# A change to a kernel

A Trainium2 kernel in raw Bass. Each change is traced through the code before it is run; then its result is given, and at the end why.

## The inputs

From the reference program:

~~~python
kernel_name = 'mk_seq_postln_d2_jaxref_r8_b3adc5'
~~~

The reference program's inputs, by name, type and shape:

~~~text
L0_attn_x: float32 [4, 1024, 128]
L0_attn_W_in: float32 [512, 128]
L0_attn_conv_w: float32 [256, 1, 4]
L0_attn_conv_b: float32 [256]
L0_attn_W_x: float32 [33, 256]
L0_attn_W_dt: float32 [256, 1]
L0_attn_b_dt: float32 [256]
L0_attn_A_log: float32 [256, 16]
L0_attn_D_param: float32 [256]
L0_attn_W_out: float32 [128, 256]
L0_ffn_gate_w: float32 [16, 128]
L0_ffn_w_gate_up: float32 [16, 128, 128]
L0_ffn_w_down: float32 [16, 64, 128]
L0_ffn_shared_w_gate: float32 [352, 128]
L0_ffn_shared_w_up: float32 [352, 128]
L0_ffn_shared_w_down: float32 [128, 352]
L0_ffn_shared_gate_w: float32 [1, 128]
L1_attn_W_ih: float32 [80, 128]
L1_attn_W_hh: float32 [80, 20]
L1_attn_b_ih: float32 [80]
L1_attn_b_hh: float32 [80]
L1_attn_W_mu: float32 [3, 20]
L1_attn_b_mu: float32 [3]
L1_attn_W_sig: float32 [1, 20]
L1_attn_b_sig: float32 [1]
L1_ffn_router_w: float32 [4, 128, 4]
L1_ffn_router_b: float32 [4, 4]
L1_ffn_ln_g: float32 [4, 4, 128]
L1_ffn_ln_b: float32 [4, 4, 128]
L1_ffn_w1: float32 [4, 4, 128, 512]
L1_ffn_b1: float32 [4, 4, 512]
L1_ffn_w2: float32 [4, 4, 512, 128]
L1_ffn_b2: float32 [4, 4, 128]
~~~

## The kernel

This version passes the check below. Parts that the changes do not touch are left out, as marked.

~~~python
from contextlib import ExitStack
import concourse.bass as bass
from concourse import mybir
F32 = mybir.dt.float32
BF16 = mybir.dt.bfloat16
ALU = mybir.AluOpType
ACT = mybir.ActivationFunctionType
P = 128
B, T, D = 4, 1024, 128
TAPS = 4
DI, S = 256, 16
NB = DI // P
HALF = 512
NH = T // HALF
CH = 128
NCH = T // CH
CT = B * CH
E0, F0, SH = 16, 64, 352
SB = -(-SH // P)
U0 = E0 * F0 // P + SB
PE_ = 20
L, E1, F1 = 4, 4, 512
FB = F1 // P
EPS = 1e-5
NEVER = -3.0e38
RING = 8
ROWS = 3
def program(nc, A, out):
    with ExitStack() as ctx:
        def sem(name):
            return ctx.enter_context(nc.semaphore(name))
        body(nc, A, ctx, sem, out)
def body(nc, A, ctx, sem, out):
    def sbuf(name, shape, dt=F32):
        return ctx.enter_context(nc.sbuf_tensor(name, shape, dt))
    def psum(name, shape, dt=F32):
        return ctx.enter_context(nc.psum_tensor(name, shape, dt))
    PAD = TAPS - 1
    NS = NB * S
# ... lines 40 to 45 left out
    b_dt = sbuf("b_dt", [P, NB])
    a_neg = sbuf("a_neg", [P, NB, S])
    d_par = sbuf("d_par", [P, NB])
    w_out = sbuf("w_out", [P, NB, P])
# ... lines 50 to 53 left out
    ssm = sbuf("ssm", [2 * S + 1, CT])
    delta = sbuf("delta", [P, NB, B, CH])
    du = sbuf("du", [P, NB, CT])
    y = sbuf("y", [P, NB, CT])
    weighed = sbuf("weighed", [P, 2, CT])
    t_abs, t_inc = y, weighed
    rows = sbuf("rows", [P, ROWS, 2, CT])
    decay = sbuf("decay", [P, RING, B, CH])
    drive = sbuf("drive", [P, 2, B, CH])
    state = sbuf("state", [P, 2, B, CH])
    kc = sbuf("kc", [P, NB, S, B])
    carry = sbuf("carry", [P, NB, S, B])
    rows_dram = nc.dram_tensor("rows_dram", [2, 2, S, CT], F32, kind="Internal").ap()
    comb0_dram = nc.dram_tensor("comb0_dram", [2, E0, CT], F32, kind="Internal").ap()
    comb1_dram = nc.dram_tensor("comb1_dram", [2, E1, CT], F32, kind="Internal").ap()
    w1_dram = nc.dram_tensor("w1_dram", [L * E1, P, F1], F32, kind="Internal").ap()
    ones = sbuf("ones", [P, 1])
    scratch = sbuf("scratch", [P, 1])
    mean_w = sbuf("mean_w", [P, P])
    minus_half = sbuf("minus_half", [P, B])
    w_router0 = sbuf("w_router0", [P, E0])
    w_gate = sbuf("w_gate", [P, U0, P])
# ... lines 76 to 150 left out
    result = sbuf("result", [P, CT])
    p_turn = [psum(f"p_turn{k}", [P, CT]) for k in range(2)]
    p_hid = psum("p_hid", [P, 2, CT])
    p_acc1 = psum("p_acc1", [P, CT])
    p_misc1 = psum("p_misc1", [P, CT])
    p_gate = psum("p_gate", [P, CT])
    p_up = psum("p_up", [P, CT])
    gate_bank = lambda i: p_turn[i % 2].rearrange("p (b t) -> p b t", b=B)
    acc0_bank = lambda q: p_turn[q % 2]
    class Norm:
        def __init__(self, name, misc, small, centred, square):
# ... lines 162 to 173 left out
            self.out_done = sem(name + "_out_done")
    n0 = Norm("n0", p_gate, p_up, hid0, silu)
    n1 = Norm("n1", p_misc1, p_acc1, mdrive, esig)
    m_loaded = sem("m_loaded")
    m_prep = sem("m_prep")
# ... lines 179 to 198 left out
    kc_done = sem("m_kc_done")
    y_begun = sem("m_y_begun")
    rows_loaded = [sem(f"m_rows_loaded{k}") for k in range(ROWS)]
    decay_done = sem("m_decay_done")
    driven = sem("m_driven")
    drive_done = sem("m_drive_done")
    scan_done = sem("m_scan_done")
    carried = sem("m_carried")
    weighed_done = sem("m_weighed_done")
    y_summed = sem("m_y_summed")
    gated = sem("m_gated")
# ... lines 210 to 292 left out
    NL = L + 1
    UN = E1 * FB
    tile = lambda t, j: t[:, j * P:(j + 1) * P]
    flat = lambda t: t.rearrange("p b t -> p (b t)")
    def norm_pe(nm, n, src, ready, extra=None, early=None):
        pe = nc.tensor
# ... lines 299 to 321 left out
    def norm_act(nm, n):
        yield
        nc.scalar.wait_ge(nm.centred_done, n + 1)
        nc.scalar.activation(nm.square[:, :], nm.centred[:, :], ACT.Square).then_inc(nm.square_done, 1)
        yield
        yield
        yield
        yield
# ... lines 330 to 344 left out
    def norm_pool(nm, n):
        yield
        yield
        nc.gpsimd.wait_ge(nm.var_taken, n + 1)
        nc.gpsimd.tensor_tensor(nm.rstd[:, :], nm.var[:, :], minus_half[:, :], ALU.pow).then_inc(nm.rstd_done, 1)
        yield
        yield
        yield
# ... lines 353 to 377 left out
        yield
        yield
        dve.wait_ge(s_tanh, n + 1)
        nc.vector.tensor_scalar(half[:, :, :], tanh_[:, :, :], share_of, share_of, ALU.mult, ALU.add)
        dve.wait_ge(s_step, n * 6 + 5)
        nc.vector.tensor_tensor(mask[:, :, :], left[:, :, 0:E], logit[:, :, 0:E], ALU.not_equal).then_inc(s_step, 1)
        dve.wait_ge(s_step, n * 6 + 6)
        nc.vector.tensor_tensor(comb[:, :, :], mask[:, :, :], half[:, :, :], ALU.mult).then_inc(s_comb, 1)
    def choose_act(n, arg, tanh_, s_arg, s_tanh):
        nc.scalar.wait_ge(s_arg, n + 1)
        nc.scalar.activation(tanh_[:, :, :], arg[:, :, :], ACT.Tanh).then_inc(s_tanh, 1)
    def layer0_pe(q):
        pe = nc.tensor
        if not isinstance(q, int) or q:
            pe.wait_ge(n0.out_done, 2 * q)
            pe.wait_ge(xt_ready, q)
        yield
        yield from norm_pe(n0, 2 * q, xm[:, :], (xm_done, q + 1))
        if isinstance(q, int) and q == 0:
            pe.wait_ge(loaded, 11 * 16)
        pe.wait_ge(n0.out_done, 2 * q + 1)
        for j in range(B):
            mm = nc.tensor.matmul(p_up[:, j * E0:(j + 1) * E0], tile(mid_x, j), w_router0[:, :], start=True, stop=True)
        mm.then_inc(logit_done, 1)
        yield
        nc.tensor.matmul(p_gate[:, :], w_share[:, :].to_broadcast([P, P]), mid_x[:, :], start=True, stop=True)\
            .then_inc(share_done, 1)
        for _ in range(3):
            yield
        pe.wait_ge(comb_done, q + 1)
        for j in range(B):
            mm = nc.tensor.transpose(p_up[0:E0, j * P:(j + 1) * P], comb0[:, j, :], ident[:, :])
        mm.then_inc(combT_done, 1)
        yield
        pe.wait_ge(combT_taken, q + 1)
        pe.wait_ge(share_tanh, q + 1)
        for u in range(U0):
            n = q * U0 + u
            if u:
                pe.wait_ge(act0_done, n)
            nc.tensor.matmul(p_gate[:, :], w_gate[:, u, :], mid_x[:, :], start=True, stop=True).then_inc(gate_done, 1)
            yield
            if u:
                pe.wait_ge(hid_done, n)
            nc.tensor.matmul(p_up[:, :], w_up[:, u, :], mid_x[:, :], start=True, stop=True).then_inc(up_done, 1)
            yield
            if u:
                pe.wait_ge(hidw_done, n)
                if u == 1 and q > 1:
                    pe.wait_ge(h_done, (q - 1) * CH)
                nc.tensor.matmul(acc0_bank(q)[:, :], w_down[:, u - 1, :], hid0w[:, (u - 1) % 2, :],
                                 start=(u == 1), stop=False).then_inc(down_done, 1)
            yield
        pe.wait_ge(hidw_done, (q + 1) * U0)
        nc.tensor.matmul(acc0_bank(q)[:, :], w_down[:, U0 - 1, :], hid0w[:, (U0 - 1) % 2, :],
                         start=False, stop=True).then_inc(down_done, 1)
        yield
        yield from norm_pe(n0, 2 * q + 1, res0[:, :], (n0.src_ready, q + 1))
        pe.wait_ge(n0.out_done, 2 * q + 2)
        for j in range(B):
            mm = nc.tensor.transpose(p_up[:, j * P:(j + 1) * P], tile(x2, j), ident[:, :])
        mm.then_inc(xt_done, 1)
        yield
        if q == 0:
            pe.wait_ge(loaded, 11 * 16)
        pe.wait_ge(n0.src_ready, q + 1)
        nc.tensor.matmul(gate_bank(q), w_ih[:, :], x2[:, :].rearrange("p (b t) -> p b t", b=B),
                         start=True, stop=False, skip_group_check=True).then_inc(in_gates, 1)
    def layer0_act(q):
        act = nc.scalar
        yield
        yield from norm_act(n0, 2 * q)
        yield
        act.wait_ge(share_done, q + 1)
        nc.scalar.activation(share[:, :], p_gate[:, :], ACT.Tanh, scale=0.5).then_inc(share_tanh, 1)
        yield
        choose_act(q, arg0, tanh0, arg_done, tanh_done)
        yield
        yield
        act.wait_ge(combT_done, q + 1)
        if q:
            act.wait_ge(comb_stored, 16 * q)
        nc.scalar.copy(combT0[:, :], p_up[0:E0, :]).then_inc(combT_taken, 1)
        yield
        for u in range(U0):
            n = q * U0 + u
            act.wait_ge(gate_done, n + 1)
            if u:
                act.wait_ge(act0_done, n)
            nc.scalar.activation(silu[:, :], p_gate[:, :], ACT.Tanh, scale=0.5).then_inc(silu_done, 1)
            for _ in range(3):
                yield
        yield
        yield from norm_act(n0, 2 * q + 1)
        act.wait_ge(xt_done, q + 1)
        if not isinstance(q, int) or q > 1:
            act.wait_ge(ss_done, q - 1)
        nc.scalar.copy(xtok[:, bass.ds(q, 1), :, :].rearrange("p o b d -> p (o b d)"), p_up[:, :]).then_inc(xt_ready, 1)
    def layer0_dve(q):
        dve = nc.vector
        yield
        yield from norm_dve(n0, 2 * q, xm[:, :], (xm_done, q + 1), mid_x[:, :])
        yield from choose_dve(q, E0, E0, p_up, None, logit0, left0, top0, mid0, arg0, half0, mask0, comb0, tanh0, 0.25,
                              logit_done, r_step, arg_done, tanh_done, comb_done)
        yield
# ... lines 483 to 485 left out
        def weigh(u):
            n = q * U0 + u
            if u > 1:
                dve.wait_ge(down_done, n - 1)
            dve.wait_ge(hid_done, n + 1)
            if u < E0 // 2:
                dve.wait_ge(rows0_loaded[u % 2], 32 * (q * (E0 // 4) + u // 2 + 1))
                weight = rows0[:, u % 2, :]
            else:
                dve.wait_ge(share_ready, q + 1)
                weight = share[:, :]
            nc.vector.tensor_tensor(hid0w[:, u % 2, :], hid0[:, :], weight, ALU.mult).then_inc(hidw_done, 1)
        for u in range(U0):
# ... lines 499 to 503 left out
            if u:
                dve.wait_ge(hidw_done, n)
            nc.vector.scalar_tensor_tensor(out=hid0[:, :], in0=silu[:, :], scalar=1.0, in1=p_gate[:, :],
                                           op0=ALU.add, op1=ALU.mult).then_inc(act0_done, 1)
            yield
            dve.wait_ge(act0_done, n + 1)
            dve.wait_ge(up_done, n + 1)
            nc.vector.tensor_tensor(hid0[:, :], hid0[:, :], p_up[:, :], ALU.mult).then_inc(hid_done, 1)
            yield
        weigh(U0 - 1)
        dve.wait_ge(down_done, (q + 1) * U0)
        if not isinstance(q, int) or q:
            dve.wait_ge(in_gates, q)
        nc.vector.tensor_tensor(res0[:, :], mid_x[:, :], acc0_bank(q)[:, :], ALU.add).then_inc(n0.src_ready, 1)
        yield
        yield from norm_dve(n0, 2 * q + 1, res0[:, :], (n0.src_ready, q + 1), x2[:, :])
    LAYER = UN + 7
    att_slots = lambda q: 17 + q + 1
    past = lambda q: q * (q + 1) // 2
    FOLD = 19 + 3 * U0
    def layer1_pe(q):
        pe = nc.tensor
        pe.wait_ge(h_done, (q + 1) * CH)
        if not isinstance(q, int) or q:
            pe.wait_ge(n1.out_done, q * NL)
        pe.wait_ge(dt_taken, min(q + 4, NCH) * NB)
# ... lines 530 to 536 left out
        for _ in range(4):
# ... lines 538 to 540 left out
        for i in range(q + 1):
# ... lines 542 to 549 left out
            for j in range(B):
                mm = nc.tensor.matmul(tile(p_acc1, j), tile(weights, j), xtok[:, i, j, :],
                                 start=(i == 0 and j == 0), stop=False, skip_group_check=True)
            mm.then_inc(ctx_part, 1)
            yield
        pe.wait_ge(ws_done, past(q + 1))
        for j in range(B):
            mm = nc.tensor.matmul(p_misc1[:, j:j + 1], tile(at_s[:, 1, :], j), ones[:, :], start=True, stop=True)
        mm.then_inc(ss_summed, 1)
        for _ in range(6):
            yield
        pe.wait_ge(nt_done, q + 1)
        for j in range(B):
            mm = nc.tensor.transpose(tile(p_misc1, j), ntok[:, j, :], ident[:, :])
        mm.then_inc(x3t_done, 1)
        yield
        def mean_of_two(n):
            pe.wait_ge(g_summed, n * E1 - 1)
            nc.tensor.matmul(p_misc1[:, :], mean_w[:, :], part[:, :], start=True, stop=False, skip_group_check=True)
            pe.wait_ge(g_weighted, n * E1)
            nc.tensor.matmul(p_misc1[:, :], mean_w[:, :], terms[:, (E1 - 1) % 2, :], start=False, stop=True,
                             skip_group_check=True).then_inc(n1.mean_done, 1)
        for l in range(L):
            n = q * L + l
            src = x3[:, :] if l == 0 else xl[:, l % 2, :]
            def logits():
                for j in range(B):
                    mm = nc.tensor.matmul(p_hid[:, 0, j * E1:(j + 1) * E1], tile(src, j),
                                          w_router1[:, l * E1:(l + 1) * E1], start=True, stop=True)
                mm.then_inc(g_logit, 1)
            ln = norm_pe(n1, q * NL + l, src, (n1.src_ready, q * NL + l + 1), logits, (lambda: mean_of_two(n)) if l else None)
            for s_ in range(5):
                next(ln)
                if s_ == 4:
                    pe.wait_ge(g_comb, n + 1)
                    for j in range(B):
# ... lines 586 to 589 left out
            for v in range(UN + 2):
# ... lines 591 to 599 left out
                if v >= 2:
# ... lines 601 to 603 left out
                    if f == 0:
                        pe.wait_ge(w2_loaded[e], 16 * (n + 1))
                    if f == 0 and e >= 2:
                        pe.wait_ge(g_weighted, n * E1 + e - 1)
                    nc.tensor.matmul((p_misc1, p_acc1)[e % 2][:, :], w2[:, e, f, :], hid1[:, w % 2, :],
                                     start=(f == 0), stop=(f == FB - 1)).then_inc(g_y, 1)
                yield
        yield from norm_pe(n1, q * NL + L, xl[:, L % 2, :], (n1.src_ready, (q + 1) * NL), None, lambda: mean_of_two((q + 1) * L))
    def layer1_act(q):
        act = nc.scalar
        for _ in range(3):
            yield
        act.wait_ge(mup_done, q * 4 + 4)
        nc.scalar.activation(esig[:, :], p_hid[:, 1, :], ACT.Exp, scale=-1.0).then_inc(esig_done, 1)
        for _ in range(4):
            yield
        for i in range(q + 1):
# ... lines 621 to 627 left out
            act.wait_ge(q_done, past(q) + i + 1)
            nc.scalar.activation(at_w[:, i % 2, :], at_q[:, :], ACT.Exp, scale=-1.0).then_inc(w_done, 1)
            yield
        for _ in range(9):
            yield
        act.wait_ge(x3t_done, q + 1)
        nc.scalar.copy(x3[:, :], p_misc1[:, :]).then_inc(n1.src_ready, 1)
        yield
        for l in range(L):
            n = q * L + l
            ln = norm_act(n1, q * NL + l)
            for s_ in range(5):
                next(ln)
                if s_ == 2:
                    choose_act(n, arg1, tanh1, g_arg, g_tanh)
                if s_ == 4:
                    act.wait_ge(g_combT, n + 1)
                    if n:
                        act.wait_ge(g_comb_stored, 16 * n)
                    nc.scalar.copy(combT1[:, :], p_hid[0:E1, 1, :]).then_inc(g_combT_taken, 1)
                    act.preload_act_table(ACT.Gelu)
                yield
            for v in range(UN + 2):
                if v < UN:
# ... lines 652 to 654 left out
                    nc.scalar.activation(hid1[:, v % 2, :], p_hid[:, v % 2, :], ACT.Gelu,
                                         bias=b1f[:, l * UN + v:l * UN + v + 1]).then_inc(g_gelu, 1)
                    if v == UN - 1 and l < L - 1 and q + 3 < NCH:
                        act.preload_act_table(ACT.Exp)
                yield
        yield from norm_act(n1, q * NL + L)
    def layer1_dve(q):
# ... lines 662 to 711 left out
        dve.wait_ge(ss_summed, q + 1)
        nc.vector.tensor_scalar(ss[:, :], p_misc1[:, 0:B], 1e-24, None, ALU.max).then_inc(ss_done, 1)
        yield
        yield
        dve.wait_ge(rn_done, q + 1)
        dve.wait_ge(xt_ready, q + 1)
        for j in range(B):
            mm = nc.vector.scalar_tensor_tensor(out=rtok[:, j, :], in0=tile(p_acc1, j), scalar=rnorm[:, j:j + 1],
                                                in1=xtok[:, bass.ds(q, 1), j, :].rearrange("p o d -> p (o d)"),
                                                op0=ALU.mult, op1=ALU.add)
# ... lines 722 to 743 left out
        for l in range(L):
# ... lines 745 to 747 left out
            ch = choose_dve(n, E1, 8, p_hid[:, 0, :], b_router1[:, l, :, :], logit1, left1, top1, mid1, arg1, half1, mask1, comb1, tanh1, 0.5,
                            g_logit, g_step, g_arg, g_tanh, g_comb)
            for s_ in range(5):
                next(ln)
                next(ch, None)
                yield
            def weigh(e):
                m = n * E1 + e
                dve.wait_ge(g_y, n * UN + (e + 1) * FB)
                dve.wait_ge(g_rows_loaded[e // 2], 16 * (n + 1))
                nc.vector.scalar_tensor_tensor(out=terms[:, e % 2, :], in0=(p_misc1, p_acc1)[e % 2][:, :],
                                               scalar=b2[:, l * E1 + e:l * E1 + e + 1], in1=comb_b[:, e, :],
                                               op0=ALU.add, op1=ALU.mult).then_inc(g_weighted, 1)
            def add(e):
# ... lines 762 to 766 left out
                first = part[:, :] if l == L - 1 else src
                if e == 0 and l == L - 1:
                    dve.wait_ge(g_x, q + 1)
                nc.vector.tensor_tensor(xl[:, (l + 1) % 2, :] if done else part[:, :], part[:, :] if e else first,
# ... lines 771 to 773 left out
            for v in range(UN + 2):
# ... lines 775 to 778 left out
                if v == UN + 1:
                    weigh(E1 - 1)
                    add(E1 - 1)
                if l == L - 1 and v == 4:
                    nc.vector.tensor_tensor(part[:, :], src, x3[:, :], ALU.add).then_inc(g_x, 1)
                yield
        if not isinstance(q, int) or q:
            dve.wait_ge(stored, q * 16)
        yield from norm_dve(n1, q * NL + L, xl[:, L % 2, :], (n1.src_ready, (q + 1) * NL), result[:, :])
    def layer1_pool(q):
        pool = nc.gpsimd
        for _ in range(8):
# ... lines 791 to 810 left out
        pool.wait_ge(ss_done, q + 1)
        nc.gpsimd.tensor_tensor(rnorm[:, :], ss[:, :], minus_half[:, :], ALU.pow).then_inc(rn_done, 1)
        yield
        yield
        yield
        pool.wait_ge(vt_done, q + 1)
        nc.gpsimd.tensor_tensor(rstd_t[:, :], vtok[:, :], minus_half[:, :], ALU.pow).then_inc(rs_done, 1)
        for _ in range(4):
            yield
# ... lines 820 to 823 left out
    def layer0_pool(q):
        yield
        yield from norm_pool(n0, 2 * q)
        for _ in range(6 + 3 * U0):
            yield
        yield from norm_pool(n0, 2 * q + 1)
    def lstm_pe(i):
        pe = nc.tensor
        pe.wait_ge(h_ready, 2)
        for t in range(CH):
            if i or t:
                pe.wait_ge(h_done, i * CH + t)
            before = hist[:, i % 2, :, t - 1:t] if t else hist[:, 1 - i % 2, :, CH - 1:CH]
            nc.tensor.matmul(gate_bank(i)[:, :, t:t + 1], w_hh[:, :], before,
                             start=False, stop=False, skip_group_check=True).then_inc(gates_done, 1)
            yield
    def lstm_act(i):
        act = nc.scalar
        for t in range(CH):
            n = i * CH + t
            act.wait_ge(gates_done, n + 1)
            gates = gate_bank(i)[0:96, :, t:t + 1].rearrange("p b o -> p (b o)")
            nc.scalar.activation(gates, gates, ACT.Tanh, scale=0.5).then_inc(act_done, 1)
            nc.scalar.activation(cand[:, :], gate_bank(i)[96:128, :, t:t + 1].rearrange("p b o -> p (b o)"), ACT.Tanh)\
                .then_inc(cand_done, 1)
            act.wait_ge(cell_done, n + 1)
            nc.scalar.activation(cell_t[64:64 + PE_, :], cell[32:32 + PE_, :], ACT.Tanh, scale=0.5).then_inc(cell_tanh, 1)
            yield
    def lstm_dve(i):
        dve = nc.vector
        for t in range(CH):
# ... lines 855 to 865 left out
            dve.wait_ge(cell_tanh, n + 1)
            if t == 0 and i > 1:
                dve.wait_ge(mup_done, 4 * (i - 1))
            nc.vector.scalar_tensor_tensor(out=hist[0:PE_, i % 2, :, t:t + 1], in0=gate_bank(i)[64:64 + PE_, :, t:t + 1],
# ... lines 870 to 872 left out
    PRE = 11
    def mamba_pre_pe(u):
        pe = nc.tensor
        x = lambda k: xin[:, u % 2, :, k:k + CH]
        def taps(j, ks):
            for k in ks:
                mm = nc.tensor.matmul(p_hid[:, 1 - j, :].rearrange("p (b t) -> p b t", b=B), w_tap[:, j, k, :], x(k),
                                      start=(k == 0), stop=(k == TAPS - 1))
            if k == TAPS - 1:
                mm.then_inc(conv_done, 1)
# ... lines 883 to 902 left out
        if u > 3:
            pe.wait_ge(n1.out_done, (u - 3) * NL)
        for j, bank in ((0, p_acc1), (1, p_misc1)):
            nc.tensor.matmul(bank[:, :].rearrange("p (b t) -> p b t", b=B), w_in[:, DI + j * P:DI + (j + 1) * P], x(PAD),
                             start=True, stop=True).then_inc(mz_done, 1)
# ... lines 908 to 915 left out
        pe.wait_ge(mz_taken, u * NB + 1)
        for j, bank in ((0, p_hid[:, 0, :]), (1, p_acc1[:, :])):
            nc.tensor.matmul(bank, w_dt[:, j * P:(j + 1) * P], ssm[:, :], start=True, stop=True).then_inc(dt_done, 1)
        yield
        yield
        yield
    def mamba_pre_act(u):
# ... lines 923 to 937 left out
        act.wait_ge(mz_done, u * NB + 1)
        nc.scalar.activation(zs[:, 0, :], p_acc1[:, :], ACT.Silu).then_inc(mz_taken, 1)
        yield
        act.wait_ge(ssm_done, u + 1)
        if u:
            act.wait_ge(ssm_stored, 16 * u)
        nc.scalar.copy(ssm[:, :], p_hid[0:2 * S + 1, 1, :]).then_inc(ssm_taken, 1)
        act.wait_ge(mz_done, u * NB + 2)
        nc.scalar.activation(zs[:, 1, :], p_misc1[:, :], ACT.Silu).then_inc(mz_taken, 1)
        yield
        yield
        for j, bank in ((0, p_hid[:, 0, :]), (1, p_acc1[:, :])):
            act.wait_ge(dt_done, u * NB + j + 1)
            nc.scalar.activation(t_abs[:, j, :], bank, ACT.Abs, bias=b_dt[:, j:j + 1]).then_inc(dt_abs, 1)
            nc.scalar.activation(flat(delta[:, j, :, :]), bank, ACT.Relu, bias=b_dt[:, j:j + 1]).then_inc(dt_taken, 1)
            yield
    def mamba_pre_sp(u):
        for _ in range(8):
            yield
        nc.sync.wait_ge(ssm_taken, u + 1)
        nc.sync.dma_start(rows_dram[u % 2].rearrange("k s t -> (k s) t"), ssm[0:2 * S, :]).then_inc(ssm_stored, 16)
        yield
        yield
        nc.sync.wait_ge(ssm_stored, 16 * (u + 1))
        for s_ in range(ROWS):
            load_rows(u, s_)
        yield
    def load_rows(u, s_):
        n = u * S + s_
        if n >= ROWS:
            nc.sync.wait_ge(weighed_done, (n - ROWS + 1) * NB)
        nc.sync.dma_start(rows[:, n % ROWS, :, :], rows_dram[u % 2, :, s_, :].rearrange("(o k) t -> o k t", o=1).to_broadcast([P, 2, CT]))\
            .then_inc(rows_loaded[n % ROWS], 16)
    def rows_ready(eng, u, s_):
        n = u * S + s_
        eng.wait_ge(rows_loaded[n % ROWS], 16 * (n // ROWS + 1))
    SOFT = 13
    def mamba_soft_act(u):
        act = nc.scalar
        for j in range(NB):
            act.wait_ge(dt_abs, u * NB + j + 1)
            nc.scalar.activation(t_abs[:, j, :], t_abs[:, j, :], ACT.Exp, scale=-1.0).then_inc(soft_exp, 1)
            yield
        yield
        yield
        for j in range(NB):
            act.wait_ge(soft_step, u * NB + j + 1)
            nc.scalar.activation(t_abs[:, j, :], t_abs[:, j, :], ACT.Ln, bias=1.0).then_inc(soft_ln, 1)
        act.preload_act_table(ACT.Exp)
        for _ in range(6):
            yield
        act.wait_ge(kc_arg, (u + 1) * NB)
        nc.scalar.activation(kc[:, :, :, :], kc[:, :, :, :], ACT.Exp).then_inc(kc_exp, 1)
        for _ in range(3):
            yield
    def mamba_soft_dve(u):
# ... lines 994 to 1005 left out
        for j in range(NB):
            dve.wait_ge(soft_fixed, u * NB + j + 1)
            nc.vector.tensor_tensor(flat(delta[:, j, :, :]), flat(delta[:, j, :, :]), t_abs[:, j, :], ALU.add).then_inc(delta_done, 1)
            yield
            dve.wait_ge(delta_done, u * NB + j + 1)
            nc.vector.tensor_tensor(du[:, j, :], flat(delta[:, j, :, :]), xd[:, j, :], ALU.mult).then_inc(du_done, 1)
            yield
        for _ in range(3):
            yield
    def mamba_soft_pool(u):
        pool = nc.gpsimd
        for _ in range(5):
# ... lines 1018 to 1022 left out
        for j in range(NB):
            pool.wait_ge(delta_done, u * NB + j + 1)
            nc.gpsimd.tensor_tensor(kc[:, j, :, :], a_neg[:, j, :].rearrange("p (s o) -> p s o", o=1).to_broadcast([P, S, B]),
                                    delta[:, j, :, 0:1].rearrange("p b o -> p o b").to_broadcast([P, S, B]),
                                    ALU.mult).then_inc(kc_arg, 1)
            nc.gpsimd.tensor_scalar(y[:, j, :], xd[:, j, :], d_par[:, j:j + 1], None, ALU.mult).then_inc(y_begun, 1)
# ... lines 1029 to 1033 left out
        if u:
            pool.wait_ge(carried, u * NS)
        nc.gpsimd.tensor_tensor(kc[:, :, :, :].rearrange("p j s b -> p (j s b)"), kc[:, :, :, :].rearrange("p j s b -> p (j s b)"),
                                carry[:, :, :, :].rearrange("p j s b -> p (j s b)"), ALU.mult).then_inc(kc_done, 1)
        yield
        put_drive(u, 0)
        yield
    def put_drive(u, k):
        pool = nc.gpsimd
        n, s_, j = u * NS + k, k // NB, k % NB
        if k < NB:
            pool.wait_ge(du_done, u * NB + j + 1)
        rows_ready(pool, u, s_)
        if n >= 2:
            pool.wait_ge(scan_done, n - 1)
        nc.gpsimd.tensor_tensor(flat(drive[:, n % 2, :, :]), du[:, j, :], rows[:, (u * S + s_) % ROWS, 0, :], ALU.mult).then_inc(driven, 1)
        pool.wait_ge(driven, n + 1)
        pool.wait_ge(kc_done, u + 1)
        first = drive[:, n % 2, :, 0:1].rearrange("p b o -> p (b o)")
        nc.gpsimd.tensor_tensor(first, first, kc[:, j, s_, :], ALU.add).then_inc(drive_done, 1)
    def mamba_scan_pool(u, early):
        pool = nc.gpsimd
        for k in range(NS):
            n, j = u * NS + k, k % NB
            if k + 1 < NS:
                put_drive(u, k + 1)
            yield
            if not early:
                pool.wait_ge(weighed_done, n + 1)
                if k < NB:
                    pool.wait_ge(y_begun, u * NB + j + 1)
                else:
                    pool.wait_ge(y_summed, n - 1)
                nc.gpsimd.tensor_tensor(y[:, j, :], y[:, j, :], weighed[:, n % 2, :], ALU.add).then_inc(y_summed, 1)
            yield
    def mamba_scan_pe(u, early):
        pe = nc.tensor
        for k in range(NS):
            n, j = u * NS + k, k % NB
            if early and k < NB:
                pe.wait_ge(y_begun, u * NB + j + 1)
                if k == 0:
                    pe.wait_ge(dt_taken, (u + 1) * NB)
                nc.tensor.matmul(p_hid[:, j, :], ident[:, :], y[:, j, :], start=True, stop=False, skip_group_check=True)
            yield
            if early:
                pe.wait_ge(weighed_done, n + 1)
                nc.tensor.matmul(p_hid[:, j, :], ident[:, :], weighed[:, n % 2, :], start=False, stop=(k >= NS - NB),
                                 skip_group_check=True).then_inc(y_summed, 1)
            yield
    def mamba_scan_act(u, early):
        act = nc.scalar
        for k in range(NS):
            n = u * NS + k
            if k:
                save_carry(u, k - 1)
            yield
            yield
    def save_carry(u, k):
        n, s_, j = u * NS + k, k // NB, k % NB
        nc.scalar.wait_ge(scan_done, n + 1)
        nc.scalar.wait_ge(kc_done, u + 1)
        nc.scalar.copy(carry[:, j, s_, :], state[:, n % 2, :, CH - 1:CH].rearrange("p b o -> p (b o)")).then_inc(carried, 1)
    def mamba_scan_dve(u, early):
        dve = nc.vector
        for k in range(NS):
            n, s_ = u * NS + k, k // NB
            dve.wait_ge(decay_done, n + 1)
            dve.wait_ge(drive_done, n + 1)
            if n >= 2:
                dve.wait_ge(carried, n - 1)
                dve.wait_ge(weighed_done, n - 1)
            nc.vector.tensor_tensor_scan(flat(state[:, n % 2, :, :]), flat(decay[:, n % RING, :, :]), flat(drive[:, n % 2, :, :]), 0.0,
                                         ALU.mult, ALU.add).then_inc(scan_done, 1)
            yield
            rows_ready(dve, u, s_)
            if n >= 2:
                dve.wait_ge(y_summed, n - 1)
            if k == 0:
                dve.wait_ge(soft_fixed, (u + 1) * NB)
            dve.wait_ge(scan_done, n + 1)
            nc.vector.tensor_tensor(weighed[:, n % 2, :], flat(state[:, n % 2, :, :]), rows[:, (u * S + s_) % ROWS, 1, :],
                                    ALU.mult).then_inc(weighed_done, 1)
            yield
    def mamba_scan_sp(u, early):
        for k in range(NS):
            s_, j = k // NB, k % NB
            if j == 1 and s_ + ROWS - 1 < S and s_:
                load_rows(u, s_ + ROWS - 1)
            yield
            yield
    def decays(u):
        act = nc.scalar
        for k in range(NS):
            n, s_, j = u * NS + k, k // NB, k % NB
            if k < NB:
                act.wait_ge(delta_done, u * NB + j + 1)
            if n >= RING:
                act.wait_ge(scan_done, n - RING + 1)
            nc.scalar.activation(decay[:, n % RING, :, 1:CH], delta[:, j, :, 1:CH], ACT.Exp, scale=a_neg[:, j, s_:s_ + 1])\
                .then_inc(decay_done, 1)
            yield
    def mamba_leave_act(u, early):
        save_carry(u, NS - 1)
        for _ in range(3):
            yield
    def mamba_leave_dve(u, early):
        dve = nc.vector
        dve.wait_ge(y_summed, (u + 1) * NS)
        for j in range(NB):
            nc.vector.tensor_tensor(du[:, j, :], p_hid[:, j, :] if early else y[:, j, :], zs[:, j, :], ALU.mult).then_inc(gated, 1)
        yield
        yield
        dve.wait_ge(out_done, u + 1)
        if u:
            dve.wait_ge(n0.centred_done, 2 * u - 1)
        nc.vector.tensor_tensor(xm[:, :].rearrange("p (b t) -> p b t", b=B), xin[:, u % 2, :, PAD:],
                                (p_acc1[:, :] if early else p_hid[:, 0, :]).rearrange("p (b t) -> p b t", b=B),
                                ALU.add).then_inc(xm_done, 1)
        yield
    def mamba_leave_pe(u, early):
        pe = nc.tensor
        yield
        pe.wait_ge(gated, (u + 1) * NB)
        if u > 2:
            pe.wait_ge(g_gelu, (u - 2) * L * UN)
        for j in range(NB):
            mm = nc.tensor.matmul(p_acc1[:, :] if early else p_hid[:, 0, :], w_out[:, j, :], du[:, j, :],
                                  start=(j == 0), stop=(j == NB - 1))
        mm.then_inc(out_done, 1)
        yield
        yield
    def mamba_leave_sp(u, early):
        yield
        yield
        if u + 2 < NCH:
            nc.sync.wait_ge(xm_done, u + 1)
            load_x(u + 2)
        yield
    def bulk_sp():
        sp = nc.sync
        for dst, name in ((w_router0[:, :], "w_router0T"), (w_share[:, :], "w_shareT"),
                          (w_gate[:, :, :], "w_gateT"), (w_up[:, :, :], "w_upT"), (w_down[:, :, :], "w_downT"),
                          (w_ih[:, :], "w_ihT"), (w_hh[:, :], "w_hhT"), (hist[PE_:PE_ + 2, :, :, :], "c_ones"),
                          (w_mu[:, :], "w_muT"), (icol[:, :], "c_icol"), (causal[:, :], "c_causal")):
            sp.dma_start(dst, A[name]).then_inc(loaded, 16)
            yield
        for dst, name in ((ln_g[:, :], "ln_gT"), (ln_b[:, :], "ln_bT"), (b1[:, :], "b1T"), (b2[:, :], "b2T")):
            sp.dma_start(dst, A[name]).then_inc(loaded_w, 16)
            yield
# ... lines 1184 to 1195 left out
    def load_x(u):
        nc.sync.dma_start(xin[:, u % 2, :, :], A["xT"][:, :, u * CH - PAD:(u + 1) * CH]).then_inc(xin_loaded[u % 2], 16)
    def fold_pe():
# ... lines 1199 to 1201 left out
        for k in range(L * E1):
            yield
            pe.wait_ge(raw_loaded[k % E1], 16 * (k // E1 + 1))
            for f in range(FB):
                mm = nc.tensor.matmul(p_acc1[:, k * FB + f:k * FB + f + 1], w1[:, k % E1, f * P:(f + 1) * P], ln_b[:, k:k + 1],
                                      start=True, stop=True)
            mm.then_inc(folded, 1)
            for _ in range(2):
                yield
        for _ in range(12):
            yield
    def fold_dve():
        dve = nc.vector
        dve.wait_ge(loaded_w, 4 * 16)
        for k in range(L * E1):
            yield
            yield
            dve.wait_ge(folded, k + 1)
            nc.vector.tensor_scalar(w1[:, k % E1, :], w1[:, k % E1, :], ln_g[:, k:k + 1], None, ALU.mult).then_inc(fold_scaled, 1)
            yield
        nc.vector.tensor_tensor(b1f[:, :], b1[:, :], p_acc1[:, 0:L * UN], ALU.add).then_inc(fold_done, 1)
        for _ in range(12):
            yield
    def load_raw(k):
        nc.sync.dma_start(w1[:, k % E1, :], A["w1T"][k]).then_inc(raw_loaded[k % E1], 16)
    def fold_sp():
        sp = nc.sync
        for k in range(L * E1):
# ... lines 1230 to 1234 left out
            yield
            if k and k + E1 - 1 < L * E1:
                sp.wait_ge(fold_stored, 16 * k)
                load_raw(k + E1 - 1)
# ... lines 1239 to 1244 left out
        for _ in range(12):
            yield
    def load_w1(n, e):
        nc.sync.dma_start(w1[:, e, :], w1_dram[(n % L) * E1 + e]).then_inc(w1_loaded[e], 16)
    def load_w2(n, e):
        nc.sync.dma_start(w2[:, e, :, :], A["w2T"][(n % L) * E1 + e]).then_inc(w2_loaded[e], 16)
    def load_steps(q):
        nc.sync.dma_start(steps[:, q % 2, :, :], A["c_steps"][q].rearrange("(o k) t -> o k t", o=1).to_broadcast([P, 2, CH]))\
            .then_inc(steps_loaded[q % 2], 16)
    def layer0_sp(q):
        sp = nc.sync
        for _ in range(12):
# ... lines 1257 to 1273 left out
        for _ in range(12):
            yield
    def layer1_sp(q):
        sp = nc.sync
        for _ in range(att_slots(q)):
# ... lines 1279 to 1282 left out
        for l in range(L):
            n = q * L + l
            for v in range(LAYER):
# ... lines 1286 to 1296 left out
                e = (w - 6) // FB
                if w >= 6 and (w - 6) % FB == 0 and e < E1 and n + 1 < NCH * L:
                    sp.wait_ge(g_h, n * UN + (e + 1) * FB)
                    load_w1(n + 1, e)
# ... lines 1301 to 1307 left out
        for _ in range(5):
# ... lines 1309 to 1311 left out
    def nothing(n):
        for _ in range(n):
            yield
    SCAN, LEAVE = 2 * NS, 3
    EARLY = 2
    PREP = NB * TAPS + 2
    L0_AT = 4
    def period(i, of, soft):
        lstm = of.get("lstm")
        lstm = lstm(i) if lstm and 0 <= i < NCH else nothing(CH if 0 <= i < NCH else 0)
        layer1 = of["layer1"](i - 1) if i >= 1 else None
        layer0 = of["layer0"](i + 1) if i + 1 < NCH and "layer0" in of else None
        fold = of["fold"]() if i == 0 and "fold" in of else None
        u = i + 2
        early = False
# ... lines 1327 to 1330 left out
        if u + 1 < NCH:
            pre, soft_next = get("pre", PRE, u + 1), get("soft", SOFT, u + 1)
        burst = of["decays"](u) if u < NCH and "decays" in of else nothing(NS)
        att = att_slots(i - 1) if layer1 else 0
        ends = att + L * LAYER + 5 if layer1 else 0
# ... lines 1336 to 1338 left out
        def advance(g, what, n):
            if done[what] <= n:
                next(g, None)
                done[what] += 1
        total = max(CH if i < NCH else 0, ends)
        tail = ends - 5
        while slot < total or (u < NCH and done["leave"] <= LEAVE) or (u + 1 < NCH and done["pre"] <= PRE) \
                or (i == 0 and done["fold"] <= fold_slots):
            next(lstm, None)
            if layer1:
                next(layer1, None)
            o = (slot - att) % LAYER
            heavy = layer1 is not None and slot >= att and 6 <= o < LAYER - 1 and slot < tail
            if layer0 and not (heavy and slot < CH) and slot >= (L0_AT if layer1 else 0):
                next(layer0, None)
            if i == 0:
                advance(fold, "fold", fold_slots) if fold else done.__setitem__("fold", done["fold"] + 1)
            if u + 1 < NCH and done["pre"] > PRE:
                advance(soft_next, "soft", SOFT)
            if u < NCH:
                if soft[1] <= SOFT:
                    next(soft[0], None)
                    soft[1] += 1
                elif layer1 is None:
                    if done["scan"] == 0:
                        for _ in range(6):
                            next(burst, None)
                    elif done["scan"] % 2 == 0:
                        next(burst, None)
                    if done["scan"] <= SCAN:
                        advance(scan, "scan", SCAN)
                elif heavy:
                    advance(scan, "scan", SCAN)
                if layer1 and att - 1 <= slot < tail - 2:
                    for _ in range({22: 1, 0: 2, 1: 2, 2: 2, 3: 1}.get(o, 0)):
                        next(burst, None)
                if slot >= tail and (done["scan"] > SCAN or (layer1 and done["scan"] >= SCAN)) and done["leave"] <= LEAVE:
                    if done["scan"] == SCAN:
                        next(scan, None)
                        done["scan"] += 1
                    advance(leave, "leave", LEAVE)
            if u + 1 < NCH and (slot >= tail if i else done["leave"] > LEAVE - 1 and done["fold"] > fold_slots):
                advance(pre, "pre", PRE)
            slot += 1
        for g in (layer1, layer0):
            for _ in g or ():
                pass
        return [soft_next, done["soft"]]
    def opening(of):
        get = lambda what, u, n, *a: of[what](u, *a) if what in of else nothing(n)
        def unit(u):
            burst = of["decays"](u) if "decays" in of else nothing(NS)
            yield from get("soft", u, SOFT)
            scan = get("scan", u, SCAN, True)
            bulk = of["bulk"]() if u == 0 and "bulk" in of else nothing(0)
            for k in range(SCAN):
                if k == 0:
                    for _ in range(6):
                        next(burst, None)
                elif k % 2 == 0:
                    next(burst, None)
                next(scan)
                if k >= 4 and k % 2 == 0:
                    next(bulk, None)
                yield
            next(scan, None)
            for _ in bulk:
                pass
            yield from get("leave", u, LEAVE, True)
            yield from get("pre", u + 1, PRE)
        for _ in get("pre", 0, PRE):
            pass
        for _ in unit(0):
            pass
        second = unit(1)
        layer0 = of["layer0"](0) if "layer0" in of else nothing(0)
        live = [second, layer0]
        while live:
            live = [g for g in live if next(g, live) is not live]
    def whole(of):
        opening(of)
        if "start" in of:
            of["start"]()
        soft = [of["soft"](2) if "soft" in of else nothing(SOFT), 0]
        for i in range(NCH + 1):
            soft = period(i, of, soft)
    with nc.Block() as block:
        @block.sync
        def _(sp):
            for dst, name in ((w_in[:, :], "w_inT"), (conv_b[:, :], "conv_bT"), (w_x[:, :, :], "w_xT"), (w_dt[2 * S:2 * S + 1, :], "w_dtT"),
                              (b_dt[:, :], "b_dtT"), (a_neg[:, :, :], "a_logT"), (d_par[:, :], "d_parT"), (ident[:, :], "c_ident"),
                              (w_out[:, :, :], "w_outT")):
                sp.dma_start(dst, A[name]).then_inc(m_loaded, 16)
            sp.dma_start(y[:, :, :].rearrange("p j t -> p (j t)"),
                         A["conv_wT"].rearrange("(o j) k c -> o (j k c)", o=1).to_broadcast([P, NB * TAPS * P])).then_inc(m_loaded, 16)
            sp.dma_start(xin[:, 0, :, PAD:], A["xT"][:, :, 0:CH]).then_inc(xin_loaded[0], 16)
            load_x(1)
            whole(dict(pre=mamba_pre_sp, bulk=bulk_sp, scan=mamba_scan_sp, leave=mamba_leave_sp, fold=fold_sp, layer0=layer0_sp, layer1=layer1_sp))
            sp.wait_ge(stored, NCH * 16)
        @block.gpsimd
        def _(pool):
            nc.gpsimd.memset(mean_w[:, :], 1.0 / D).then_inc(prep_p, 1)
            nc.gpsimd.memset(ones[:, :], 1.0).then_inc(prep_p, 1)
            nc.gpsimd.memset(minus_half[:, :], -0.5).then_inc(prep_p, 1)
            nc.gpsimd.memset(logit0[:, :, E0:], -NEVER).then_inc(prep_p, 1)
            nc.gpsimd.memset(logit1[:, :, 4:8], NEVER).then_inc(prep_p, 1)
            nc.gpsimd.memset(logit1[:, :, 8:16], -NEVER).then_inc(prep_p, 1)
            nc.gpsimd.memset(cell[:, :], 0.0).then_inc(prep_p, 1)
# ... lines 1447 to 1449 left out
            nc.gpsimd.memset(w_dt[0:2 * S, :], 0.0).then_inc(prep_p, 1)
            nc.gpsimd.memset(decay[:, :, :, 0:1], 0.0).then_inc(prep_p, 1)
            nc.gpsimd.memset(carry[:, :, :, :], 0.0).then_inc(prep_p, 1)
            pool.wait_ge(prep_p, 12)
            pool.wait_ge(m_prep, PREP)
            whole(dict(soft=mamba_soft_pool, scan=mamba_scan_pool, layer0=layer0_pool, layer1=layer1_pool))
        @block.tensor
        def _(pe):
            pe.wait_ge(prep_p, 12)
            def start():
                pe.wait_ge(loaded, 11 * 16)
                pe.wait_ge(loaded_w, 9 * 16)
                pe.wait_ge(prep_v, 3)
            of = dict(pre=mamba_pre_pe, scan=mamba_scan_pe, leave=mamba_leave_pe, fold=fold_pe, layer0=layer0_pe, layer1=layer1_pe, lstm=lstm_pe)
            whole(dict(of, start=start))
        @block.scalar
        def _(act):
            act.wait_ge(prep_p, 12)
            act.wait_ge(m_loaded, 10 * 16)
            nc.scalar.activation(a_neg[:, :, :], a_neg[:, :, :], ACT.Exp).then_inc(m_prep, 1)
            whole(dict(pre=mamba_pre_act, soft=mamba_soft_act, scan=mamba_scan_act, leave=mamba_leave_act, decays=decays,
                       layer0=layer0_act, layer1=layer1_act, lstm=lstm_act))
        @block.vector
        def _(dve):
# ... lines 1474 to 1480 left out
            dve.wait_ge(m_prep, 1 + NB * TAPS)
            nc.vector.tensor_scalar(a_neg[:, :, :], a_neg[:, :, :], -1.0, None, ALU.mult).then_inc(m_prep, 1)
            def start():
                dve.wait_ge(loaded, 11 * 16)
                dve.wait_ge(loaded_w, 9 * 16)
                nc.vector.tensor_scalar(w_hh[0:PE_, :], w_hh[0:PE_, :], 0.5, None, ALU.mult).then_inc(prep_v, 1)
                nc.vector.tensor_scalar(w_mu[0:PE_, :], w_mu[0:PE_, :], 0.5, None, ALU.mult).then_inc(prep_v, 1)
                dve.wait_ge(prep_v, 2)
                nc.vector.tensor_copy(w_mub[:, :, :], w_mu[:, :].rearrange("p (n o) -> p n o", o=1).to_broadcast([PE_ + 2, 4, P]))\
                    .then_inc(prep_v, 1)
                dve.sem_inc(h_ready, 1)
# ... lines 1492 to 1494 left out
def kernel(**a):
# ... lines 1496 to 1556 left out
    for name, v in arrays.items():
        v = np.ascontiguousarray(v)
        ins["in_" + name] = v
        A[name] = nc.dram_tensor("in_" + name, v.shape, _mybir.dt.from_np(v.dtype), kind="ExternalInput").ap()
    out = nc.dram_tensor("out_xT", (P, B, T), F32, kind="ExternalOutput").ap()
    program(nc, A, out)
    r = _run(nc, [ins], core_ids=[0])
    return r.results[0]["out_xT"].transpose(1, 2, 0)
~~~

## The check

Each version is built for the chip and then run in the instruction-level simulator with its race detector on. The run must end, and the outputs must be finite and agree with the reference within bounds. A version can fail by a data race, a semaphore race, a deadlock, NaN or inf, wrong values, a read of memory that it has not written, or a refusal by the build. The simulator fills memory that was never written with NaN and refuses most reads of bytes that still belong to an earlier tile.

## Change 1, to the kernel above

~~~diff
--- before.py
+++ after.py
@@ -425,6 +425,8 @@
                 pe.wait_ge(hidw_done, n)
                 if u == 1 and q > 1:
                     pe.wait_ge(h_done, (q - 1) * CH)
+                if u == 1 and q < 2:
+                    pe.wait_ge(carried, (q + 1) * NS)
                 nc.tensor.matmul(acc0_bank(q)[:, :], w_down[:, u - 1, :], hid0w[:, (u - 1) % 2, :],
                                  start=(u == 1), stop=False).then_inc(down_done, 1)
             yield
@@ -1089,11 +1091,20 @@
                 save_carry(u, k - 1)
             yield
             yield
+    def state_tile(u, k):
+        if u == 0 or u == 1 and k % 2 == 0:
+            return p_turn[k % 2 if u == 0 else 1][:, :]
+        return flat(state[:, k % 2, :, :])
+    def decay_tile(u, k):
+        if u < 2:
+            return ((p_gate, p_up), (p_misc1, p_acc1))[u][k % 2].rearrange("p (b t) -> p b t", b=B)
+        return decay[:, (u * NS + k) % RING, :, :]
     def save_carry(u, k):
         n, s_, j = u * NS + k, k // NB, k % NB
-        nc.scalar.wait_ge(scan_done, n + 1)
+        nc.scalar.wait_ge(weighed_done if u < 2 else scan_done, n + 1)
         nc.scalar.wait_ge(kc_done, u + 1)
-        nc.scalar.copy(carry[:, j, s_, :], state[:, n % 2, :, CH - 1:CH].rearrange("p b o -> p (b o)")).then_inc(carried, 1)
+        nc.scalar.copy(carry[:, j, s_, :], state_tile(u, k).rearrange("p (b t) -> p b t", b=B)[:, :, CH - 1:CH].rearrange("p b o -> p (b o)"))\
+            .then_inc(carried, 1)
     def mamba_scan_dve(u, early):
         dve = nc.vector
         for k in range(NS):
@@ -1103,7 +1114,7 @@
             if n >= 2:
                 dve.wait_ge(carried, n - 1)
                 dve.wait_ge(weighed_done, n - 1)
-            nc.vector.tensor_tensor_scan(flat(state[:, n % 2, :, :]), flat(decay[:, n % RING, :, :]), flat(drive[:, n % 2, :, :]), 0.0,
+            nc.vector.tensor_tensor_scan(state_tile(u, k), flat(decay_tile(u, k)), flat(drive[:, n % 2, :, :]), 0.0,
                                          ALU.mult, ALU.add).then_inc(scan_done, 1)
             yield
             rows_ready(dve, u, s_)
@@ -1112,7 +1123,7 @@
             if k == 0:
                 dve.wait_ge(soft_fixed, (u + 1) * NB)
             dve.wait_ge(scan_done, n + 1)
-            nc.vector.tensor_tensor(weighed[:, n % 2, :], flat(state[:, n % 2, :, :]), rows[:, (u * S + s_) % ROWS, 1, :],
+            nc.vector.tensor_tensor(weighed[:, n % 2, :], state_tile(u, k), rows[:, (u * S + s_) % ROWS, 1, :],
                                     ALU.mult).then_inc(weighed_done, 1)
             yield
     def mamba_scan_sp(u, early):
@@ -1128,9 +1139,12 @@
             n, s_, j = u * NS + k, k // NB, k % NB
             if k < NB:
                 act.wait_ge(delta_done, u * NB + j + 1)
-            if n >= RING:
-                act.wait_ge(scan_done, n - RING + 1)
-            nc.scalar.activation(decay[:, n % RING, :, 1:CH], delta[:, j, :, 1:CH], ACT.Exp, scale=a_neg[:, j, s_:s_ + 1])\
+            ring = 2 if u < 2 else RING
+            if n >= ring:
+                act.wait_ge(scan_done, n - ring + 1)
+            if u < 2 and k < 2:
+                nc.scalar.activation(decay_tile(u, k)[:, :, 0:1], minus_half[:, :].rearrange("p (b o) -> p b o", o=1), ACT.Copy, scale=0.0)
+            nc.scalar.activation(decay_tile(u, k)[:, :, 1:CH], delta[:, j, :, 1:CH], ACT.Exp, scale=a_neg[:, j, s_:s_ + 1])\
                 .then_inc(decay_done, 1)
             yield
     def mamba_leave_act(u, early):
@@ -1393,7 +1407,7 @@
             bulk = of["bulk"]() if u == 0 and "bulk" in of else nothing(0)
             for k in range(SCAN):
                 if k == 0:
-                    for _ in range(6):
+                    for _ in range(2):
                         next(burst, None)
                 elif k % 2 == 0:
                     next(burst, None)
~~~

### Trace

1. The diff, in order.
 - `layer0_pe`: new `pe.wait_ge(carried, (q + 1) * NS)` for q < 2, before the first write of `acc0_bank(q)`.
 - `state_tile`: unit 0 uses `p_turn[k % 2]`; unit 1 uses `p_turn[1]` on even k and SBUF `state[:, 1]` on odd k; later units use SBUF.
 - `decay_tile`: unit 0 uses `p_gate`/`p_up`, unit 1 `p_misc1`/`p_acc1`, later units the ring of 8.
 - `save_carry`: for u < 2 it waits on `weighed_done` instead of `scan_done`, and reads `state_tile`.
 - `mamba_scan_dve`: the scan and the weighing use the new tiles.
 - `decays`: ring of 2 for u < 2, plus a `Copy` into column 0 for k < 2.
 - `opening`: the first burst falls from 6 to 2.

2. `layer0_pe`, liveness. With NS = 32, q = 0 waits for carried 32 and q = 1 for 64. Increment 32 comes from `save_carry(0, 31)` in `mamba_leave_act(0)`, which ACT issues in unit 0, before `layer0_act(0)` begins. Increment 64 comes from `mamba_leave_act(1)`, still in `opening`; `layer0(1)` runs in period 0. Neither increment depends on the guarded matmul.

3. `layer0_pe`, ordering. `acc0_bank(0)` is `p_turn[0]` and `acc0_bank(1)` is `p_turn[1]`. Each carry copy now waits for `weighed_done` n + 1, and weighing waits for `scan_done` n + 1. So carried 32 covers every access of unit 0 to `p_turn[0]`. Unit 1 never touches `p_turn[0]`, so `layer0(0)` and `lstm(0)` may use it beside unit 1. Carried 64 covers all of unit 1 on `p_turn[1]`.

4. `state_tile`, the seam between units. Could n = 32 overwrite a live tile? Unit 0, k = 31 uses `p_turn[1]`, and unit 1, k = 0 also uses `p_turn[1]`. The printed waits `carried` 31 and `weighed_done` 31 before scan 32 cover only n = 30. However, scan 32 also waits `drive_done` 33. `put_drive(1, 0)` waits `kc_done` 2, and the pool's multiply behind that waits `pool.wait_ge(carried, u * NS)`, which is 32. Carry 31 itself waits `weighed_done` 32. The tile is therefore free through that chain.

5. `state_tile`, within a unit. In unit 0, n = 2 writes `p_turn[0]` after carried 1 and weighed 1, so n = 0 is finished. In unit 1, n = 34 writes `p_turn[1]` after carried 33, so n = 32 is saved. Odd n = 35 writes `state[:, 1]` after carried 34, covering n = 33. In unit 2, n = 64 takes fresh `state[:, 0]` and n = 65 takes `state[:, 1]` after carried 64. Since NS is even, k % 2 equals n % 2, and the later units are as before.

6. PSUM bank collisions. The Trainium skill's PSUM page says that two engines on one bank and quadrant at once raise an error, reads against reads included. Carry n on ACT and weighing n on DVE both read `p_turn`; the changed wait puts the carry after the weighing. DVE's next scan writes the other bank in unit 0 and SBUF in unit 1; the scan after that waits for the carry. For decays, ACT writes n after `scan_done` n - 1, meaning scan n - 2 has ended; scan n - 1 reads the other bank. No pair meets in a bank.

7. `decay_tile`, unit 0. `p_gate` and `p_up` next belong to `norm_pe(n0, 0, ...)`, which is handed `(xm_done, 1)`. That increment follows `out_done`, `gated`, and DVE's `y_summed` 32, hence all weighings and scans. The inside of `norm_pe` is partly left out; the passed pair is what the printed call shows. `layer0(0)` then holds these banks while unit 1 is elsewhere.

8. `decay_tile`, unit 1. `p_misc1` last held the gate half read by the `Silu` of `mamba_pre_act(1)`; `p_acc1` last held the dt result read by `Abs` and `Relu` there. These reads are earlier on ACT, which the skill calls strict FIFO, and `decays(1)` waits `delta_done`, built from those results. After the scans, `mamba_leave_pe(1)` writes `p_acc1` only after `gated` 4, which follows `y_summed` 64. `pre(2)` and the fold come later on PE. `p_hid`, holding the early sums, is not a decay tile.

9. Column 0. Who writes it before scan 0? `Copy` with `scale=0.0` on `minus_half` gives -0.0, a finite zero; `minus_half` is set before `prep_p` 12, which ACT waits for. The following `Exp` on the same FIFO carries `decay_done`. For k = 2 and onward, `Exp` writes only columns 1 to 127, so the zeros stay at all four batch starts. No other writer touches those banks between k = 0 and k = 31. For unit 2, the SBUF ring still has the memset column.

10. Operands. The scan takes decay from PSUM and drive from SBUF; weighing takes state from PSUM and rows from SBUF. Each has at most one PSUM input, as the PSUM page requires. Outputs in PSUM are F32. Pool reads neither the state nor the decay tiles, so it never meets PSUM. Each tile is 512 F32, exactly one bank, and no allocation is added. Later matmuls into `p_turn` begin with `start=True`, so engine-written data is not accumulated.

11. Burst count and deadlock. `opening` issues 2 decays at slot 0 and one at each even slot 2 to 62, 31 more: 33 calls cover 32 decays. At ACT slot 2, decay 2 waits `scan_done` 1 from DVE slot 0, then carry 0 waits weighing 0 from DVE slot 1. At slot 4, decay 3 waits scan 1, whose decay 1 was issued at slot 0. In the middle, at slot 32, decay 17 waits scan 15 (slot 30), and carry 15 waits weighing 15 (slot 31). Weighing 15 needs `y_summed` 14, from PE slot 27. At slot 62, decay 31 waits scan 29... the formula gives `scan_done` 30, which is scan 29, at slot 58.

12. The slot-32 figure needs correcting: decay 17 waits `scan_done` 16, scan 15, at slot 30, as written; decay 31 is issued at slot 60, not 62, and slot 62 finds the burst exhausted. All waits still point to earlier slots. Carry 31 in the leave step waits weighing 31 at slot 63. Rows loads wait on weighing, not on ACT, so no cycle closes. Interleaved `layer0(0)` keeps the same slot order on every queue.

13. Weighing. The riskiest access is scan 32 into `p_turn[1]`, whose direct waits on `carried` and `weighed_done` are one short; `pool.wait_ge(carried, u * NS)` before `kc_done` closes it. The bank hazard of the carry is closed by the `weighed_done` wait. No printed line yields a failure, so the forecast is a pass, with residual doubt in the omitted parts.

Verdict before the run: it passes the check (chance of passing: 84 in 100).

### Result

The version passed the check. It also gave the right result on a Trainium2 chip.

## Why change 1 passed

A near version failed with a data race:

~~~text
PsumBankConflict: PSUM bank conflict (core 0): Activation READ(p_turn0) and the earlier DVE READ(p_turn0) both use PSUM bank 0, partitions 0-31, and nothing orders them: the earlier instruction is DVE instruction #19 and engine Activation is only synchronized with DVE instructions through #18.
Prior Instruction I-19947 : DVE TensorTensor wait:S[m_scan_done]>=1 out=[dt.float32@weighed_set:[[1024, 128], [1, 512]]] in=[dt.float32@p_turn0_set:[[512, 128], [1, 512]], dt.float32@rows_set+512:[[3072, 128], [1, 512]]] op=AluOpType.mult  update:S[m_weighed_done]++1
[cut]
~~~

From that version to this one:

~~~diff
--- before.py
+++ after.py
@@ -1102,5 +1102,5 @@
     def save_carry(u, k):
         n, s_, j = u * NS + k, k // NB, k % NB
-        nc.scalar.wait_ge(scan_done, n + 1)
+        nc.scalar.wait_ge(weighed_done if u < 2 else scan_done, n + 1)
         nc.scalar.wait_ge(kc_done, u + 1)
         nc.scalar.copy(carry[:, j, s_, :], state_tile(u, k).rearrange("p (b t) -> p b t", b=B)[:, :, CH - 1:CH].rearrange("p b o -> p (b o)"))\
~~~

The easiest place to break was the read of the scan result by two engines. `state_tile` puts it in `p_turn`, where DVE weighs it and ACT copies its last column. The deciding rule is on the Trainium skill's PSUM page: two engines in one bank and quadrant at once collide, reads against reads included.

The line that keeps it right is `nc.scalar.wait_ge(weighed_done if u < 2 else scan_done, n + 1)`. Weighing n itself waits `scan_done` n + 1, so the copy follows both DVE accesses.

The near version waited on `scan_done` alone. Its message names I-19947, the TensorTensor that reads `p_turn0` and increments `m_weighed_done`, and says ACT is synchronized only through DVE instruction #18. I-19947, DVE instruction #19, waits `m_scan_done` >= 1 and is weighing 0. The ACT instruction is not printed; it is likely carry copy 0. In the kernel before the change `state` was SBUF, so two readers needed no order. The near version on a chip: not run.

The unit seam holds too. Scan 32 rewrites `p_turn[1]` after `drive_done` 33, which depends on `kc_done` 2, whose multiply waits `carried` 32. That carry copy waits `weighed_done` 32.

The trace in hindsight. The forecast was right. Step 6 decided it: it cites reads against reads and closes the pair with the `weighed_done` wait, exactly what the near version lacks. Step 4 closes the seam correctly.

Step 11 is false in "At slot 62, decay 31": two decays at slot 0 and one per even slot put decay 31 at slot 60, as step 12 then says. Step 12 is false in "The slot-32 figure needs correcting": decay 17 waits `scan_done` 16, scan 15 at slot 30, as step 11 had it. Its "All waits still point to earlier slots" is too broad: scan 0 waits for decay 0 of its own slot 0, which closes no cycle.

Step 9's "gives -0.0" rests on a bias that is not printed; a zero of either sign serves. Step 7 rests partly on the left-out body of `norm_pe`. The pass settles these doubts for this version.

To carry over. When a tile that two engines read moves from SBUF to PSUM, check that a wait orders the readers against each other by bank and quadrant, since a wait on the producer alone leaves the reads free to collide.
